# A change to a kernel

A Trainium2 kernel in raw Bass for eight cores. Each change is traced through the code before it is run; then its result is given, and at the end why.

## The inputs

The reference program's inputs, by name, type and shape, before any split over the cores:

~~~text
L0_attn_x: float32 [8, 2048, 1024]
L0_attn_time_decay: float32 [1024]
L0_attn_time_first: float32 [1024]
L0_attn_time_mix_k: float32 [1, 1, 1024]
L0_attn_time_mix_v: float32 [1, 1, 1024]
L0_attn_time_mix_r: float32 [1, 1, 1024]
L0_attn_W_k: float32 [1024, 1024]
L0_attn_W_v: float32 [1024, 1024]
L0_attn_W_r: float32 [1024, 1024]
L0_attn_W_o: float32 [1024, 1024]
L0_ffn_wqkv: float32 [2, 1024, 1536]
L0_ffn_q_scale: float32 [2, 64]
L0_ffn_k_scale: float32 [2, 64]
L0_ffn_wo: float32 [2, 512, 1024]
L0_ffn_ln_g: float32 [2, 1024]
L0_ffn_ln_b: float32 [2, 1024]
L0_ffn_w1: float32 [2, 1024, 5460]
L0_ffn_b1: float32 [2, 5460]
L0_ffn_w2: float32 [2, 2730, 1024]
L0_ffn_b2: float32 [2, 1024]
~~~

## The kernel

This version passes the check below. Parts that the changes do not touch are left out, as marked.

~~~python
import math
import numpy as np
from contextlib import ExitStack
import concourse.bass as bass
import concourse.mybir as mybir
from concourse.bass_utils import run_bass_kernel_spmd
F32 = mybir.dt.float32
BF16 = mybir.dt.bfloat16
AF = mybir.ActivationFunctionType
ALU = mybir.AluOpType
AX = mybir.AxisListType
T = 2048
D = 1024
CH = 8
NCORES = 8
HEADS = 8
DH = 64
INNER = 512
HID = 2730
NJ = 22
NSLOT = 44
WIN = 512
FT = 512
NF = T // FT
NT = T // 128
# ... lines 26 to 31 stand in the diff
    base = (2.0 * i + 0.4 * 64.0) / (1.4 * 64.0)
    t = np.arange(T, dtype=np.float64)
    ang = t[:, None] * inv_freq[None, :]
    power = (t - T // 2) / float(WIN // 2)
    scl = base[None, :] ** power[:, None]
    cos = np.cos(ang)
    sin = np.sin(ang)
    def mk(tabc, tabs):
        cs = np.concatenate([tabc, tabc], 1)
        sn = np.concatenate([-tabs, tabs], 1)
        return cs, sn
    csq, snq = mk(cos * scl * 8.0, sin * scl * 8.0)
    csk, snk = mk(cos / scl, sin / scl)
    rot = np.concatenate([csq, csk, snq, snk], 1)
    rot = np.ascontiguousarray(rot, np.float32)
    cbf = {}
    segsbf = []
    def addbf(name, arr):
        cbf[name] = np.asarray(arr, np.float32)
        segsbf.append(name)
    addbf("ident", np.eye(128, dtype=np.float32))
    a = np.arange(128)[:, None]
    j = np.arange(128)[None, :]
    addbf("maskA", np.where(j >= a, 0.0, NEG))
    addbf("maskB", np.where(j <= a, 0.0, NEG))
    resident = ["ident", "maskA", "maskB"]
    return cbf, segsbf, rot, resident
def _pack(cdict, order):
    offs = {}
    cols = 0
    for nm in order:
        a = cdict[nm].reshape(128, -1)
        offs[nm] = (cols, a.shape[1])
# ... lines 65 to 73 left out
        self.sem = sem
# ... lines 75 to 82 left out
    def at(self, *name):
        return self.table.get(name, 1) if self.dry else self.table[name]
# ... lines 85 to 91 left out
def build(nc):
    dt = lambda nm, shp, k=None: (nc.dram_tensor(nm, shp, F32, kind=k)
                                  if k else nc.dram_tensor(nm, shp, F32)).ap()
    x_h = dt("x", [T, D], "ExternalInput")
    out_h = dt("out", [T, D], "ExternalOutput")
# ... lines 97 to 102 left out
    wkT_h = dt("wkT", [D, D], "ExternalInput")
    wvT_h = dt("wvT", [D, D], "ExternalInput")
    wrT_h = dt("wrT", [D, D], "ExternalInput")
    woT_h = dt("woT", [D, D], "ExternalInput")
    wqkv_h = dt("wqkv", [2, D, 1536], "ExternalInput")
    wof_h = dt("wof", [2, INNER, D], "ExternalInput")
    w1i_h = dt("w1i", [2, D, NSLOT * 128], "ExternalInput")
    w2p_h = dt("w2p", [2, NJ * 128, D], "ExternalInput")
    x1_h = nc.dram_tensor("x1", [T, D], BF16).ap()
    ya_h = dt("ya", [T + 1, D])
    yb_h = dt("yb", [T + 1, D])
    b2r_h = dt("b2r", [2, D], "ExternalInput")
    es = ExitStack()
    with es:
        sem = lambda nm: es.enter_context(nc.semaphore(nm))
        pe_done, dve_done, act_done, pool_done = (
            Done(sem("pe_done")), Done(sem("dve_done")),
            Done(sem("act_done")), Done(sem("pool_done")))
        ENGINES = (pe_done, dve_done, act_done, pool_done)
        smw_in, cbf_in, zero_out = sem("smw_in"), sem("cbf_in"), sem("zero_out")
# ... lines 123 to 132 left out
        ya_out = [[sem(f"ya{l}{k}_out") for k in range(3)] for l in range(2)]
# ... lines 134 to 155 left out
        WK = fsb("WK", [128, CH, D], BF16)
        WV = fsb("WV", [128, CH, D], BF16)
        WR = fsb("WR", [128, CH, D], BF16)
        WO = fsb("WO", [128, CH, D], BF16)
        XA = fsb("XA", [128, 2, D], F32)
        XB = fsb("XB", [128, 2, D], F32)
        HT = fsb("HT", [128, 2, D], BF16)
        H = fsb("H", [128, 2, CH, FT + 2], BF16)
        DX = fsb("DX", [128, CH, FT], BF16)
        XK = fsb("XK", [128, CH, FT], BF16)
        XV = fsb("XV", [128, CH, FT], BF16)
        XR = fsb("XR", [128, CH, FT], BF16)
        WKVR = fsb("WKVR", [128, 2, CH, FT], BF16)
# ... lines 169 to 173 left out
        SG = fsb("SG", [128, 2, 2, FT], BF16)
        RG = fsb("RG", [128, 2, 2, FT], BF16)
        VT = fsb("VT", [128, 2, 2, FT], BF16)
        BB = fsb("BB", [128, 2, FT + 2], BF16)
        AA = fsb("AA", [128, 2, FT + 2], BF16)
        UN = fsb("UN", [128, 2, FT], BF16)
        QD = fsb("QD", [128, 2, FT], F32)
        RQ = fsb("RQ", [128, 2, FT], BF16)
        Z = fsb("Z", [128, 2, D], F32)
        X1T = fsb("X1T", [128, 2, D], BF16)
        CPP = fsb("CPP", [128, CH], F32)
        CBB = fsb("CBB", [128, CH], BF16)
        CAA = fsb("CAA", [128, CH], BF16)
        NU = fsb("NU", [128, CH], F32)
        TM = fsb("TM", [128, 3, CH], F32)
        BS1 = fsb("BS1", [128, 12], F32)
        BS2 = fsb("BS2", [128, 12], F32)
        MV1 = fsb("MV1", [128, NT, 4], F32)
        MV2 = fsb("MV2", [128, 2, 4], F32)
        MV3 = fsb("MV3", [128, 2, 4], F32)
        ZJ = fsb("ZJ", [128, D], BF16)
        PK = front.enter_context(nc.psum_tensor("pk", [128, 2048], F32))
        PR = front.enter_context(nc.psum_tensor("pr", [128, 1024], F32))
        PO = front.enter_context(nc.psum_tensor("po", [128, 1024], F32))
        front.close()
        class Attn:
            def __init__(self, l):
                pa = ExitStack()
                asb = lambda nm, shp, dty: pa.enter_context(
                    nc.sbuf_tensor(nm + f"_l{l}", shp, dty))
                self.WQKV = asb("WQKV", [128, CH, 1536], BF16)
                asb("W1HOLE", [128, 32768], BF16)
                self.WOF = asb("WOF", [128, 4, D], BF16)
# ... lines 207 to 229 stand in the diff
                pa.close()
            def bank(self, b):
                return self.PS[:, 512 * b:512 * b + 512]
            def slot(self, hp):
                return 1536 if hp == 3 else 0
            def score(self, hp):
                return self.PS[:, self.slot(hp):self.slot(hp) + 1280]
            def spare(self, hp):
                o = self.slot(hp) + 1280
                return self.PS[:, o:o + 256].bitcast(BF16)
            def qkv(self, n, i):
                return self.bank(i if n == 0 else 3 + i)
            def wo(self, half):
                return self.bank(3 + half)
            def hqt(self, n):
                return self.bank((2, 5, 7)[n]).bitcast(BF16)
            def qkt(self):
                return self.bank(5).bitcast(BF16)
            def ptr(self):
                return self.bank(6).bitcast(BF16)
            def o(self):
                return self.bank(7)
        class Ffn:
            def __init__(self, l):
                pb = ExitStack()
                bsb = lambda nm, shp, dty: pb.enter_context(
                    nc.sbuf_tensor(nm + f"_l{l}", shp, dty))
                self.W1G = [None] * 6
                for g in (4, 5, 0, 1, 2, 3):
                    self.W1G[g] = bsb(f"W1G{g}", [128, CH, 1024 if g < 5 else 512], BF16)
                self.W2P = bsb("W2P", [128, NJ, 1024], BF16)
                self.HACT = bsb("HACT", [128, NJ, FT], BF16)
                self.HB = bsb("HB", [128, CH, FT], BF16)
                self.ZN = bsb("ZN", [128, 4, D], BF16)
                self.YL = bsb("YL", [128, 2, D], F32)
                self.YS = bsb("YS", [128, 3, D], F32)
                self.B2 = bsb("B2B", [128, D], F32)
                self.GE = bsb("GE", [128, 2, FT], BF16)
                self.X1 = bsb("X1T", [128, 2, D], BF16)
# ... lines 269 to 275 left out
                self.TP = [ps(f"tp{i}", 1024, BF16) for i in range(2)]
                pb.close()
        A, F = [], []
        for l in range(2):
            A.append(Attn(l))
            F.append(Ffn(l))
# ... lines 282 to 307 left out
        def tr_pe(pe, t):
# ... lines 309 to 312 left out
            for c in range(CH):
# ... lines 314 to 316 left out
        def gemm_pe(pe, dst, W, X, oc, *name):
            for kc in range(CH):
                i = pe.matmul(dst, W[:, kc, oc * 128:oc * 128 + 128], X[:, kc, :],
                              start=(kc == 0), stop=(kc == CH - 1))
            i.then_inc(pe_done.sem, pe_done.tick(*name))
        def out_pe(pe, g):
# ... lines 323 to 326 left out
            elif g == 13:
# ... lines 328 to 330 left out
            for half in range(2):
                for kc in range(CH):
                    i = pe.matmul(po(g)[:, 512 * half:512 * half + 512],
                                  WKVR[:, bb % 2, kc, tc * 128:tc * 128 + 128],
                                  WO[:, kc, 512 * half:512 * half + 512],
                                  start=(kc == 0), stop=(kc == CH - 1))
# ... lines 337 to 379 left out
        def hq_pe(pe, l, n):
            R = A[l]
            pe.wait_ge(yt_in[l][n % 4], 32 * (n // 4 + 1))
            for c in range(CH):
                i = pe.transpose(R.hqt(n)[:, c * 128:c * 128 + 128],
                                 R.YT[:, n % 4, c * 128:c * 128 + 128], cbf("ident"))
            i.then_inc(pe_done.sem, pe_done.tick("ht", l, n))
        def hq_half(pe, l, n, half):
            R = A[l]
            pe.wait_ge(yt_in[l][n % 4], 32 * (n // 4 + 1))
            qk_tr(pe, R.spare(1 + half), R.YT[:, n % 4, 512 * half:512 * half + 512])
        def qkv_pe(pe, l, n, w):
            R = A[l]
            if w == 0:
                pe.wait_ge(dve_done.sem, dve_done.at("hq", l, n, 1))
                if n == 2:
                    pe.wait_ge(dve_done.sem, dve_done.at("t2", l, 1, 1))
                    pe.wait_ge(act_done.sem, act_done.at("sq", l, 1, 0))
                elif n > 2:
                    pe.wait_ge(act_done.sem, act_done.at("ex", l, n - 3, 3, 1))
            for kc in range(CH):
                i = pe.matmul(R.qkv(n, w), R.HQ[:, n % 2, kc, :],
                              R.WQKV[:, kc, 512 * w:512 * w + 512],
                              start=(kc == 0), stop=(kc == CH - 1))
# ... lines 404 to 409 left out
        def score_pe(pe, l, n, hp):
            R = A[l]
            S = R.score(hp)
            ch = window(n)
            if hp == 0:
                pe.wait_ge(act_done.sem, act_done.at("kr", l, n))
                pe.wait_ge(act_done.sem, act_done.at("qz", l, n))
                if n:
                    pe.wait_ge(act_done.sem, act_done.at("ex", l, n - 1, 2, 1))
                    if n + 2 < NT:
                        pe.wait_ge(dve_done.sem, dve_done.at("hq", l, n + 2, 1))
                else:
                    pe.wait_ge(dve_done.sem, dve_done.at("t2", l, 0, 1))
                    pe.wait_ge(act_done.sem, act_done.at("sq", l, 0, 0))
                    pe.wait_ge(pool_done.sem, pool_done.at("qz", l, 1))
            elif hp == 1:
                pe.wait_ge(act_done.sem, act_done.at("ex", l, n, 0, 1))
                if n + 3 < NT:
                    hq_half(pe, l, n + 3, 0)
            elif hp == 2:
                pe.wait_ge(act_done.sem, act_done.at("ex", l, n, 1, 1))
# ... lines 431 to 433 left out
            else:
                if n:
                    pe.wait_ge(dve_done.sem, dve_done.at("ya", l, n - 1, 1))
                if n + 1 < NT:
                    pe.wait_ge(act_done.sem, act_done.at("kr", l, n + 1))
                if n == 0:
                    pe.wait_ge(dve_done.sem, dve_done.at("t2", l, 2, 1))
# ... lines 441 to 459 left out
        def ptr_pe(pe, l, n, hp, h):
            R = A[l]
            nk = len(window(n))
            u = 4 * n + hp
            pe.wait_ge(act_done.sem, act_done.at("ex", l, n, hp, h))
            if h:
                pe.wait_ge(act_done.sem, act_done.at("pt", l, n, hp, 0))
            elif u:
# ... lines 468 to 474 left out
            i.then_inc(pe_done.sem, pe_done.tick("tp", l, n, hp, h))
        def pv_pe(pe, l, n, hp):
            R = A[l]
# ... lines 478 to 495 left out
        def ot_pe(pe, l, n):
            R = A[l]
# ... lines 498 to 502 left out
        def qkt_pe(pe, l, n):
            R = A[l]
            if n + 1 < NT:
                pe.wait_ge(act_done.sem, act_done.at("vr", l, n + 1))
            else:
                pe.wait_ge(act_done.sem, act_done.at("ex", l, n - 2, 3, 1))
            pe.wait_ge(pool_done.sem, pool_done.at("qn", l, n))
            qk_tr(pe, R.qkt()[:, 0:512], R.QKB[:, n % 2, 0:512])
            qk_tr(pe, R.qkt()[:, 512:1024], R.QKB[:, n % 2, 512:1024]
                  ).then_inc(pe_done.sem, pe_done.tick("qkt", l, n))
        def wo_pe(pe, l, n, half):
            R = A[l]
            if half == 0:
                pe.wait_ge(act_done.sem, act_done.at("of", l, n))
                if n + 3 < NT:
                    pe.wait_ge(dve_done.sem, dve_done.at("t2", l, n + 3, 1))
                    pe.wait_ge(act_done.sem, act_done.at("sq", l, n + 3, 0))
                else:
                    pe.wait_ge(act_done.sem, act_done.at("ex", l, n if n + 1 == NT else n, 3, 1))
# ... lines 522 to 526 left out
        def attn_pe(pe, l):
            R = A[l]
            for n in range(3):
                if l == 0:
                    if n == 0:
                        pe.wait_ge(dve_done.sem, dve_done.at("dd", NPS - 1))
                    elif n == 1:
# ... lines 534 to 542 left out
            qk_tr(pe, R.ptr()[:, 0:512], R.QKB[:, 0, 0:512])
            qk_tr(pe, R.ptr()[:, 512:1024], R.QKB[:, 0, 512:1024]
                  ).then_inc(pe_done.sem, pe_done.tick("qkt", l, 0))
            score_pe(pe, l, 0, 0)
            for n in range(NT):
                ahead = n + 2 < NT
                if ahead:
                    qkv_pe(pe, l, n + 2, 0)
                if n:
                    pv_pe(pe, l, n - 1, 3)
                ptr_pe(pe, l, n, 0, 0)
                ptr_pe(pe, l, n, 0, 1)
                score_pe(pe, l, n, 1)
                if ahead:
                    qkv_pe(pe, l, n + 2, 1)
                if n:
                    ot_pe(pe, l, n - 1)
                if ahead:
                    qkv_pe(pe, l, n + 2, 2)
                pv_pe(pe, l, n, 0)
                ptr_pe(pe, l, n, 1, 0)
                if n:
                    wo_pe(pe, l, n - 1, 0)
                if n + 1 < NT:
                    qkt_pe(pe, l, n + 1)
                score_pe(pe, l, n, 2)
                ptr_pe(pe, l, n, 1, 1)
                if n:
                    wo_pe(pe, l, n - 1, 1)
                score_pe(pe, l, n, 3)
                ptr_pe(pe, l, n, 2, 0)
                pv_pe(pe, l, n, 1)
                ptr_pe(pe, l, n, 2, 1)
                if n + 1 < NT:
# ... lines 577 to 605 stand in the diff
                    jp = j % 2
                    if fb == 0 and j % 4 == 0:
                        pe.wait_ge(w1_in[l][j // 4], 16)
                    if fb or j >= 2:
                        pe.wait_ge(dve_done.sem,
                                   dve_done.at("hact", l, fb, j - 2) if j >= 2
                                   else dve_done.at("hact", l, fb - 1, NJ - 2 + j))
                    for bank, s_ in ((R.BG[jp], 2 * j + 1), (R.BA[jp], 2 * j)):
                        for kc in range(CH):
                            i = pe.matmul(bank[:],
                                          R.W1G[j // 4][:, kc, s_ % 8 * 128:
                                                        s_ % 8 * 128 + 128],
                                          R.HB[:, kc, :], start=(kc == 0),
                                          stop=(kc == CH - 1))
                        i.then_inc(pe_done.sem,
                                   pe_done.tick("w1g" if s_ % 2 else "w1a", l, fb, j))
                if fb == 0:
                    pe.wait_ge(w2_in[l], 96)
                for tc in range(4):
                    for half in range(2):
                        first = tc == 0 and half == 0
                        if first:
                            pe.wait_ge(dve_done.sem, dve_done.at("hact", l, fb, NJ - 3))
                            if fb:
                                pe.wait_ge(dve_done.sem, dve_done.at("ys", l, fb - 1, 3, 0))
                        elif fb or tc:
                            pe.wait_ge(dve_done.sem,
                                       dve_done.at("ys", l, fb, tc - 1, half) if tc
                                       else dve_done.at("ys", l, fb - 1, 3, 1))
                        for j in range(NJ):
                            if first and j >= NJ - 2:
                                pe.wait_ge(dve_done.sem, dve_done.at("hact", l, fb, j))
                            i = pe.matmul(R.BY[half][:],
                                          R.HACT[:, j, tc * 128:tc * 128 + 128],
                                          R.W2P[:, j, half * 512:half * 512 + 512],
                                          start=(j == 0), stop=(j == NJ - 1))
                        i.then_inc(pe_done.sem, pe_done.tick("w2", l, fb, tc, half))
                    if tc < 2 and fb + 1 < NF:
                        zt_pe(pe, l, fb + 1, tc)
# ... lines 645 to 664 left out
        def z_v(v, g):
# ... lines 666 to 670 left out
            else:
                v.wait_ge(zero_out, 32)
# ... lines 673 to 818 left out
        def hq_v(v, l, n):
            R = A[l]
# ... lines 821 to 823 left out
            v.tensor_copy(R.HQ[:, n % 2, :, :],
                          R.hqt(n).rearrange("p (c n) -> p c n", c=8)
                          ).then_inc(dve_done.sem, dve_done.tick("hq", l, n, 1))
        def hqh_v(v, l, n, half):
            R = A[l]
            v.wait_ge(pe_done.sem, pe_done.at("s", l, n - 3, 1 + half))
            v.tensor_copy(R.HQ[:, n % 2, 4 * half:4 * half + 4, :],
                          R.spare(1 + half).rearrange("p (c n) -> p c n", c=4)
                          ).then_inc(dve_done.sem, dve_done.tick("hq", l, n, half))
        def rope_v(v, l, n, w):
            R = A[l]
            p = n % 2
            qk = R.qkv(n, w).rearrange("p (h d) -> p h d", h=8)
            t1 = R.T1[:, p, 512 * w:512 * w + 512].rearrange("p (h d) -> p h d", h=8)
            t2 = R.T2[:, p, 512 * w:512 * w + 512].rearrange("p (h d) -> p h d", h=8)
            rt = R.RT[:, n // 4 % 2, n % 4, :].rearrange("p (s w d) -> p s w d", s=2, w=2)
# ... lines 840 to 845 left out
            v.tensor_tensor(t1, qk, rt[:, 0, w].unsqueeze(1).to_broadcast([128, 8, 64]),
                            ALU.mult).then_inc(dve_done.sem, dve_done.tick())
            v.tensor_tensor(t2[:, :, 0:32], qk[:, :, 32:64],
                            rt[:, 1, w, 0:32].unsqueeze(1).to_broadcast([128, 8, 32]),
                            ALU.mult).then_inc(dve_done.sem, dve_done.tick())
            v.tensor_tensor(t2[:, :, 32:64], qk[:, :, 0:32],
                            rt[:, 1, w, 32:64].unsqueeze(1).to_broadcast([128, 8, 32]),
                            ALU.mult).then_inc(dve_done.sem, dve_done.tick("t2", l, n, w))
        def ss_v(v, l, n):
            R = A[l]
# ... lines 856 to 858 left out
            v.reduce_sum(R.SS[:, n % 2, :], R.SQ[:].rearrange("p (h d) -> p h d", h=16),
# ... lines 860 to 863 left out
        def max_v(v, l, n, hp):
            R = A[l]
# ... lines 866 to 868 left out
            if u >= 2:
                v.wait_ge(act_done.sem, act_done.at("ex", l, (u - 2) // 4, (u - 2) % 4, 1))
# ... lines 871 to 875 left out
        def pt_v(v, l, n, hp):
            R = A[l]
            nk = 128 * len(window(n))
            u = 4 * n + hp
            v.wait_ge(pe_done.sem, pe_done.at("tp", l, n, hp, 1))
# ... lines 881 to 884 left out
        def on_v(v, l, n):
            R = A[l]
            v.wait_ge(act_done.sem, act_done.at("ex", l, n, 3, 1))
# ... lines 888 to 890 left out
                         ).then_inc(dve_done.sem, dve_done.tick("rc", l, n))
            v.wait_ge(pe_done.sem, pe_done.at("pv", l, n, 3))
            v.wait_ge(dve_done.sem, dve_done.at("rc", l, n))
            v.tensor_tensor(R.OTK[:, n % 2, :].rearrange("p (h d) -> p h d", h=8),
                            R.o().rearrange("p (h d) -> p h d", h=8),
                            R.RC[:, n % 2, :].unsqueeze(2).to_broadcast([128, 8, 64]),
                            ALU.mult
                            ).then_inc(dve_done.sem, dve_done.tick("on", l, n))
        def ya_v(v, l, n, half):
            R = A[l]
            if half == 0:
                v.wait_ge(yr_in[l][n % 3], 16 * (n // 3 + 1))
            v.wait_ge(pe_done.sem, pe_done.at("wo", l, n, half))
            yr = R.YR[:, n % 3, half * 512:half * 512 + 512]
            v.tensor_tensor(yr, yr, R.wo(half), ALU.add
                            ).then_inc(dve_done.sem, dve_done.tick("ya", l, n, half))
        def attn_v(v, l):
            for n in range(3):
                hq_v(v, l, n)
                if n < 2:
                    rope_v(v, l, n, 0)
                    rope_v(v, l, n, 1)
                    ss_v(v, l, n)
            max_v(v, l, 0, 0)
            for n in range(NT):
                ahead = n + 2 < NT
                if n:
                    on_v(v, l, n - 1)
                pt_v(v, l, n, 0)
                if ahead:
                    rope_v(v, l, n + 2, 0)
                max_v(v, l, n, 1)
                if n + 3 < NT:
# ... lines 924 to 929 stand in the diff
                if n + 3 < NT:
                    hqh_v(v, l, n + 3, 1)
                pt_v(v, l, n, 1)
                if n:
                    ya_v(v, l, n - 1, 1)
                max_v(v, l, n, 3)
# ... lines 936 to 945 stand in the diff
            for h in range(2):
                v.wait_ge(dve_done.sem, dve_done.n)
                v.bn_stats(R.BS[:, k, 6 * h:6 * h + 6], src[:, 512 * h:512 * h + 512]
                           ).then_inc(dve_done.sem, dve_done.tick())
            v.wait_ge(dve_done.sem, dve_done.n)
            v.bn_aggr(R.MV[:, k, 0:2], R.BS[:, k, :]
                      ).then_inc(dve_done.sem, dve_done.tick(*name))
        def zs_v(v, l, fb, p):
            R = F[l]
            for k in range(2):
                v.wait_ge(yl_in[l][k], 32 * (2 * fb + p + 1))
                lnstat_v(v, R, R.YL[:, k, :], k, "zv", l, fb, 2 * p + k)
        def zn_v(v, l, fb, p):
            R = F[l]
            v.wait_ge(act_done.sem, act_done.at("zr", l, fb, p))
            if fb:
                v.wait_ge(pe_done.sem, pe_done.at("zt", l, fb - 1, p, 1))
            for k in range(2):
                v.wait_ge(dve_done.sem, dve_done.n)
                v.tensor_scalar(R.ZN[:, 2 * p + k, :], R.YL[:, k, :],
                                R.MV[:, k, 0:1], R.MV[:, k, 2:3],
                                ALU.subtract, ALU.mult
                                ).then_inc(dve_done.sem,
                                           dve_done.tick("zn", l, fb, 2 * p + k))
        def hb_v(v, l, fb, p):
            R = F[l]
            for half in range(2):
                v.wait_ge(pe_done.sem, pe_done.at("zt", l, fb, p, half))
                for cc in range(4):
# ... lines 975 to 992 stand in the diff
                    v.wait_ge(pe_done.sem, pe_done.at("w1a", l, fb, j))
                    v.wait_ge(act_done.sem, act_done.at("gelu", l, fb, j))
                    v.wait_ge(dve_done.sem, dve_done.n)
                    v.scalar_tensor_tensor(R.HACT[:, j, :], R.BA[jp][:],
                                           smw(f"b1i{l}")[:, 2 * j:2 * j + 1],
                                           R.GE[:, jp, :], ALU.add, ALU.mult
                                           ).then_inc(dve_done.sem,
                                                      dve_done.tick("hact", l, fb, j))
                    if fb + 1 < NF and j in (7, 15):
                        zs_v(v, l, fb + 1, j // 8)
                    if fb + 1 < NF and j in (9, 17):
                        zn_v(v, l, fb + 1, j // 8 - 1)
                for tc in range(4):
                    n = 4 * fb + tc
                    for half in range(2):
                        v.wait_ge(pe_done.sem, pe_done.at("w2", l, fb, tc, half))
                        v.wait_ge(pool_done.sem, pool_done.at("yb2", l, n))
                        v.wait_ge(dve_done.sem, dve_done.n)
                        ys = R.YS[:, n % 3, half * 512:half * 512 + 512]
                        v.tensor_tensor(ys, ys, R.BY[half][:], ALU.add
                                        ).then_inc(dve_done.sem,
                                                   dve_done.tick("ys", l, fb, tc, half))
                    if l == 1:
                        lnstat_v(v, R, R.YS[:, n % 3, :], 2 + n % 2, "fv", n)
                    if tc < 2 and fb + 1 < NF:
                        hb_v(v, l, fb + 1, tc)
                    if l == 1:
                        v.wait_ge(act_done.sem, act_done.at("fr", n))
                        v.wait_ge(dve_done.sem, dve_done.n)
                        v.tensor_scalar(R.YS[:, n % 3, :], R.YS[:, n % 3, :],
                                        R.MV[:, 2 + n % 2, 0:1],
                                        R.MV[:, 2 + n % 2, 2:3],
                                        ALU.subtract, ALU.mult
# ... lines 1026 to 1042 left out
        def ht_s(s, t):
# ... lines 1044 to 1048 left out
            s.activation(H[:, b % 2, :, 2 + tc * 128:2 + tc * 128 + 128],
                         rot(rot_t(t)).bitcast(BF16).rearrange("p (c n) -> p c n", c=CH),
                         AF.Copy).then_inc(act_done.sem, act_done.tick("ht", t))
        def sc_s(s, m, b):
# ... lines 1053 to 1055 left out
            for c in range(CH):
# ... lines 1057 to 1099 left out
        def y0_s(s, g):
# ... lines 1101 to 1108 left out
            s.activation(MV3[:, g % 2, 2:3], MV3[:, g % 2, 1:2], AF.Ln,
                         scale=1.0 / D, bias=smw("eps")
# ... lines 1111 to 1159 left out
        def sq_s(s, l, n, w):
            R = A[l]
# ... lines 1162 to 1164 left out
            s.activation(R.SQ[:, 512 * w:512 * w + 512], R.qkv(n, w), AF.Square
                         ).then_inc(act_done.sem, act_done.tick("sq", l, n, w))
        def vr_s2(s, l, n):
            R = A[l]
# ... lines 1169 to 1171 left out
        def rn_s(s, l, n):
            R = A[l]
# ... lines 1174 to 1181 left out
        def qk_src(l, n, o):
            src = (A[l].qkt() if n else A[l].ptr())[:, o:o + 512]
            return src.rearrange("p (c n) -> p c n", c=4)
        def qz_s(s, l, n):
            R = A[l]
# ... lines 1187 to 1191 left out
        def kr_s(s, l, n):
            R = A[l]
# ... lines 1194 to 1196 left out
        def ex_s(s, l, n, hp, h):
            R = A[l]
# ... lines 1199 to 1201 left out
            if h == 0:
                s.wait_ge(dve_done.sem, dve_done.at("nb", l, n, hp))
                if u >= 2:
                    s.wait_ge(pe_done.sem, pe_done.at("tp", l, (u - 2) // 4, (u - 2) % 4, 1))
# ... lines 1206 to 1209 left out
            s.activation(R.PRB[:, u % 2, h, 0:nk], S[:, 640 * h:640 * h + nk],
                         AF.Exp, bias=R.MX[:, u % 2, h:h + 1],
                         accum_out=R.SM[:, n % 2, 2 * hp + h:2 * hp + h + 1]
                         ).then_inc(act_done.sem, act_done.tick("ex", l, n, hp, h))
        def pt_s(s, l, n, hp):
            R = A[l]
            nk = 128 * len(window(n))
            u = 4 * n + hp
            s.wait_ge(pe_done.sem, pe_done.at("tp", l, n, hp, 0))
# ... lines 1219 to 1222 left out
        def of_s(s, l, n):
            R = A[l]
            s.wait_ge(pe_done.sem, pe_done.at("ot", l, n))
            if n >= 2:
                s.wait_ge(pe_done.sem, pe_done.at("wo", l, n - 2, 1))
            s.activation(R.OF[:, n % 2, :, :],
                         R.ptr()[:, 0:512].rearrange("p (c n) -> p c n", c=4), AF.Copy
                         ).then_inc(act_done.sem, act_done.tick("of", l, n))
        def attn_s(s, l):
            for n in range(2):
                sq_s(s, l, n, 0)
                sq_s(s, l, n, 1)
                vr_s2(s, l, n)
                rn_s(s, l, n)
            qz_s(s, l, 0)
            kr_s(s, l, 0)
            for n in range(NT):
                ahead = n + 2 < NT
                ex_s(s, l, n, 0, 0)
                ex_s(s, l, n, 0, 1)
                pt_s(s, l, n, 0)
                if ahead:
                    sq_s(s, l, n + 2, 0)
                    sq_s(s, l, n + 2, 1)
                if n:
                    of_s(s, l, n - 1)
                ex_s(s, l, n, 1, 0)
                if ahead:
                    vr_s2(s, l, n + 2)
                ex_s(s, l, n, 1, 1)
                pt_s(s, l, n, 1)
                if n + 1 < NT:
                    qz_s(s, l, n + 1)
# ... lines 1256 to 1261 stand in the diff
                if ahead:
                    rn_s(s, l, n + 2)
                pt_s(s, l, n, 3)
            of_s(s, l, NT - 1)
        def rstd_s(s, R, k, w, ready, *name):
            s.wait_ge(dve_done.sem, ready)
            s.wait_ge(act_done.sem, act_done.n)
            s.activation(R.MV[:, k:k + w, 2:3], R.MV[:, k:k + w, 1:2], AF.Ln,
                         bias=smw("eps")).then_inc(act_done.sem, act_done.tick())
            s.wait_ge(act_done.sem, act_done.n)
            s.activation(R.MV[:, k:k + w, 2:3], R.MV[:, k:k + w, 2:3], AF.Exp,
# ... lines 1273 to 1280 stand in the diff
                    s.wait_ge(pe_done.sem, pe_done.at("w1g", l, fb, j))
                    if fb or j >= 2:
                        s.wait_ge(dve_done.sem,
                                  dve_done.at("hact", l, fb, j - 2) if j >= 2
                                  else dve_done.at("hact", l, fb - 1, NJ - 2 + j))
                    s.wait_ge(act_done.sem, act_done.n)
                    s.activation(R.GE[:, jp, :], R.BG[jp][:], AF.Gelu,
                                 bias=smw(f"b1i{l}")[:, 2 * j + 1:2 * j + 2]
                                 ).then_inc(act_done.sem,
                                            act_done.tick("gelu", l, fb, j))
                    if fb + 1 < NF and j in (7, 15):
                        p = j // 8
                        rstd_s(s, R, 0, 2, dve_done.at("zv", l, fb + 1, 2 * p + 1),
                               "zr", l, fb + 1, p)
                for tc in range(4 if l == 1 else 0):
                    n = 4 * fb + tc
                    rstd_s(s, R, 2 + n % 2, 1, dve_done.at("fv", n), "fr", n)
        def negmean_g(g, MV, ready, *name):
            g.wait_ge(act_done.sem, ready)
            g.tensor_scalar(MV[:, 3:4], MV[:, 0:1], MV[:, 2:3], -1.0, ALU.mult, ALU.mult
                            ).then_inc(pool_done.sem, pool_done.tick(*name))
        def nz_g(g, q):
            g.wait_ge(dve_done.sem, dve_done.at("m1", q))
            g.wait_ge(pool_done.sem, pool_done.at("n2", q))
            if q >= 2:
                g.wait_ge(act_done.sem, act_done.at("y0", q - 2))
            g.tensor_tensor(MV3[:, q % 2, 0:1], MV2[:, q % 2, 3:4], MV1[:, q, 0:1],
                            ALU.subtract
                            ).then_inc(pool_done.sem, pool_done.tick("nz", q))
        def n3_g(g, q):
            g.wait_ge(act_done.sem, act_done.at("r3", q))
            g.tensor_tensor(MV3[:, q % 2, 3:4], MV3[:, q % 2, 0:1], MV3[:, q % 2, 2:3],
                            ALU.mult
# ... lines 1314 to 1344 left out
        def front_g(g):
# ... lines 1346 to 1363 left out
            for ps in range(NPS + 6):
# ... lines 1365 to 1383 left out
                elif ps == NPS:
# ... lines 1385 to 1387 left out
                elif ps == NPS + 1:
# ... lines 1389 to 1392 left out
                elif ps <= NPS + 3:
# ... lines 1394 to 1399 left out
        def wof_g(g, l):
            g.dma_start(out=A[l].WOF[:], in_=wof_h[l].rearrange("(kc p) o -> p kc o", p=128)
                        ).then_inc(wa_in[l], 16)
        def wa_g(g, l):
            g.dma_start(out=A[l].WQKV[:], in_=wqkv_h[l].rearrange("(c p) o -> p c o", p=128)
# ... lines 1405 to 1407 left out
        def yt_g(g, l, n):
            R = A[l]
            r0 = n * 128
            if l == 0:
# ... lines 1412 to 1414 left out
                else:
                    g.wait_ge(zero_out, 32)
# ... lines 1417 to 1419 left out
            g.dma_start(out=R.YT[:, n % 4, 0:512], in_=ya_h[r0 + 1:r0 + 129, 0:512]
                        ).then_inc(yt_in[l][n % 4], 16)
            g.dma_start(out=R.YT[:, n % 4, 512:1024], in_=ya_h[r0:r0 + 128, 512:1024]
                        ).then_inc(yt_in[l][n % 4], 16)
        def rt_g(g, l, fb):
            R = A[l]
# ... lines 1426 to 1428 left out
            rt = R.RT[:, fb % 2, :, :]
            g.tensor_tensor(rt, rt, R.QKS[:].unsqueeze(1).to_broadcast([128, 4, 256]),
                            ALU.mult
                            ).then_inc(pool_done.sem, pool_done.tick("rt", l, fb))
        def qkb_g(g, l, n):
            R = A[l]
            p = n % 2
            for w in range(2):
                ws = slice(512 * w, 512 * w + 512)
                g.wait_ge(dve_done.sem, dve_done.at("t2", l, n, w))
                g.tensor_tensor(R.T1[:, p, ws], R.T1[:, p, ws], R.T2[:, p, ws], ALU.add
                                ).then_inc(pool_done.sem, pool_done.tick("ka", l, n, w))
        def qkn_g(g, l, n):
            R = A[l]
# ... lines 1443 to 1447 left out
            g.tensor_tensor(R.QKB[:, p, :].rearrange("p (h d) -> p h d", h=16),
                            R.T1[:, p, :].rearrange("p (h d) -> p h d", h=16),
# ... lines 1450 to 1452 left out
        def attn_g(g, l):
            R = A[l]
# ... lines 1455 to 1486 left out
        def w1_g(g, l, i):
            je = min(4 * i + 4, NJ)
            g.dma_start(out=F[l].W1G[i][:],
# ... lines 1490 to 1492 left out
        def yb2_g(g, l, n):
            R = F[l]
# ... lines 1495 to 1497 left out
        def fo_g(g, m):
            R = F[1]
# ... lines 1500 to 1504 left out
        def ffn_g(g, l):
            R = F[l]
# ... lines 1507 to 1535 left out
        def front_y(y):
# ... lines 1537 to 1540 left out
            y.dma_start(out=ya_h[0:1, :], in_=Z[0:1, 1, :]).then_inc(zero_out, 16)
            y.dma_start(out=yb_h[0:1, :], in_=Z[0:1, 1, :]).then_inc(zero_out, 16)
# ... lines 1543 to 1556 left out
                                in_=Z[:, g % 2, :]).then_inc(y0_out[g % 2], 16)
                if ps == NPS + 1:
                    y.wait_ge(dve_done.sem, dve_done.at("wk", NPS - 1))
                    y.wait_ge(act_done.sem, act_done.at("rq", NPS - 1))
                    tables_y(y, 0)
        def yr_y(y, l, n):
            if l == 0:
                y.wait_ge(y0_out[n % 2], 16 * (n // 2 + 1))
            if n >= 3:
                y.wait_ge(ya_out[l][n % 3], 16 * (n // 3))
            y.dma_start(out=A[l].YR[:, n % 3, :],
                        in_=ya_h[1 + n * 128:1 + n * 128 + 128, :]
                        ).then_inc(yr_in[l][n % 3], 16)
        def rt_y(y, l, fb):
            if fb >= 2:
                y.wait_ge(dve_done.sem, dve_done.at("t2", l, 4 * fb - 5, 1))
            y.dma_start(out=A[l].RT[:, fb % 2, :, :],
                        in_=rot_h[fb * FT:fb * FT + FT, :]
                        .rearrange("(t p) c -> p t c", p=128)
                        ).then_inc(rot_in[l][fb % 2], 16)
        def tables_y(y, l):
            y.dma_start(out=A[l].QKS[:], in_=qks_h[l:l + 1, :].to_broadcast([128, 256])
                        ).then_inc(qks_in[l], 16)
            rt_y(y, l, 0)
            rt_y(y, l, 1)
        def attn_y(y, l):
            R = A[l]
            if l:
                y.wait_ge(pe_done.sem, pe_done.at("w2", 0, NF - 1, 3, 1))
                wait_stores(y, yf_out[0], 4 * NF)
                tables_y(y, 1)
            for n in range(3):
                yr_y(y, l, n)
# ... lines 1590 to 1606 stand in the diff
                y.dma_start(out=R.YL[:, tc % 2, 0:512],
                            in_=yb_h[1 + r0:1 + r0 + 128, 0:512]
                            ).then_inc(yl_in[l][tc % 2], 16)
                y.dma_start(out=R.YL[:, tc % 2, 512:1024],
                            in_=yb_h[r0:r0 + 128, 512:1024]
                            ).then_inc(yl_in[l][tc % 2], 16)
        def ys_y(y, l, n):
            R = F[l]
            if n >= 3:
                y.wait_ge(yf_out[l][n % 3], 16 * (n // 3))
            y.dma_start(out=R.YS[:, n % 3, :], in_=yb_h[1 + n * 128:1 + n * 128 + 128, :]
                        ).then_inc(ys_in[l][n % 3], 16)
            if l == 1:
                if n >= 2:
                    y.wait_ge(pool_done.sem, pool_done.at("fo", n - 2))
                y.dma_start(out=R.X1[:, n % 2, :], in_=x1_h[n * 128:n * 128 + 128, :]
                            ).then_inc(x1_in[n % 2], 16)
        def ffn_y(y, l):
            R = F[l]
            y.wait_ge(pe_done.sem, pe_done.at("wo", l, NT - 1, 1))
# ... lines 1627 to 1633 stand in the diff
                if fb + 1 < NF:
                    yl_y(y, l, fb + 1)
                for tc in range(4):
                    n = 4 * fb + tc
                    if n + 2 < 4 * NF:
                        ys_y(y, l, n + 2)
                    if l == 0:
                        y.wait_ge(dve_done.sem, dve_done.at("ys", l, fb, tc, 1))
                        y.dma_start(out=ya_h[1 + n * 128:1 + n * 128 + 128, :],
                                    in_=R.YS[:, n % 3, :]
                                    ).then_inc(yf_out[l][n % 3], 16)
                    else:
                        y.wait_ge(pool_done.sem, pool_done.at("fo", n))
                        y.dma_start(out=out_h[n * 128:n * 128 + 128, :],
                                    in_=R.YS[:, n % 3, :]
                                    ).then_inc(yf_out[l][n % 3], 16)
            if l == 1:
                wait_stores(y, yf_out[1], 4 * NF)
        def tensor_program(pe):
            rwkv_pe(pe)
            for l in range(2):
                attn_pe(pe, l)
                ffn_pe(pe, l)
        def vector_program(v):
            rwkv_v(v)
            for l in range(2):
                attn_v(v, l)
                ffn_v(v, l)
        def scalar_program(s):
            rwkv_s(s)
            for l in range(2):
                attn_s(s, l)
                ffn_s(s, l)
# ... lines 1667 to 1726 left out
def _prep_weights(inp):
# ... lines 1728 to 1739 left out
    w1i = np.zeros((2, D, NSLOT, 128), np.float32)
# ... lines 1741 to 1744 left out
    d["w1i"] = w1i.reshape(2, D, NSLOT * 128)
    w2 = inp["L0_ffn_w2"]
    w2p = np.zeros((2, NJ * 128, D), np.float32)
# ... lines 1748 to 1769 left out
~~~

## The check

Each version is built for the chip and then run in the instruction-level simulator with its race detector on. The run must end, and the outputs must be finite and agree with the reference within bounds. A version can fail by a data race, a semaphore race, a deadlock, NaN or inf, wrong values, a read of memory that it has not written, or a refusal by the build. The simulator fills memory that was never written with NaN and refuses most reads of bytes that still belong to an earlier tile.

## Change 1, to the kernel above

~~~diff
--- before.py
+++ after.py
@@ -26,6 +26,7 @@
 NPS = 4 * NF
 NEG = -1.0e30
 RING = 8
+YRGAP = 128
 def _host_consts():
     i = np.arange(32, dtype=np.float64)
     inv_freq = 1.0 / (10000.0 ** (2.0 * i / 64.0))
@@ -207,23 +208,24 @@
                 self.KR = asb("KR", [128, 4, RING, 128], BF16)
                 self.VR = asb("VR", [128, RING, 512], BF16)
                 self.QZ = asb("QZ", [128, 2, 4, 3, 128], BF16)
-                self.T1 = asb("T1", [128, 2, 1024], F32)
-                self.T2 = asb("T2", [128, 2, 1024], F32)
-                self.SQ = asb("SQ", [128, 1024], F32)
-                self.QKB = asb("QKB", [128, 2, 1024], BF16)
                 self.PRB = asb("PRB", [128, 2, 2, 640], BF16)
                 self.PTB = asb("PTB", [128, 2, 2, 640], BF16)
                 self.OTK = asb("OTK", [128, 2, 512], BF16)
                 self.OF = asb("OF", [128, 2, 4, 128], BF16)
-                self.YT = asb("YT", [128, 4, D], BF16)
-                self.HQ = asb("HQ", [128, 2, CH, 128], BF16)
-                self.RT = asb("RT", [128, 2, 4, 256], F32)
-                self.QKS = asb("QKS", [128, 256], F32)
                 self.SS = asb("SS", [128, 2, 16], F32)
                 self.RN = asb("RN", [128, 4, 16], F32)
                 self.MX = asb("MX", [128, 2, 2], F32)
                 self.SM = asb("SM", [128, 2, 8], F32)
                 self.RC = asb("RC", [128, 2, 8], F32)
+                self.T1 = asb("T1", [128, 2, 1024], F32)
+                self.T2 = asb("T2", [128, 2, 1024], F32)
+                self.SQ = asb("SQ", [128, 1024], F32)
+                self.QKB = asb("QKB", [128, 2, 1024], BF16)
+                self.YT = asb("YT", [128, 4, D], BF16)
+                self.HQ = asb("HQ", [128, 2, CH, 128], BF16)
+                self.RT = asb("RT", [128, 2, 4, 256], F32)
+                self.QKS = asb("QKS", [128, 256], F32)
+                asb("YRGAP", [128, YRGAP], F32)
                 self.YR = asb("YR", [128, 3, D], F32)
                 self.PS = pa.enter_context(
                     nc.psum_tensor(f"psa_l{l}", [128, 4096], F32))
@@ -577,29 +579,38 @@
                     score_pe(pe, l, n + 1, 0)
                 ptr_pe(pe, l, n, 3, 0)
                 pv_pe(pe, l, n, 2)
+                if n + 1 == NT:
+                    zt_pe(pe, l, 0, 0)
                 ptr_pe(pe, l, n, 3, 1)
             pv_pe(pe, l, NT - 1, 3)
+            zt_pe(pe, l, 0, 1)
             ot_pe(pe, l, NT - 1)
             wo_pe(pe, l, NT - 1, 0)
             wo_pe(pe, l, NT - 1, 1)
+        def tp(l, fb, p, half):
+            if fb:
+                return F[l].TP[half][:]
+            return A[l].bank((0, 1, 2, 5)[2 * p + half]).bitcast(BF16)
         def zt_pe(pe, l, fb, p):
             R = F[l]
             pe.wait_ge(dve_done.sem, dve_done.at("zn", l, fb, 2 * p + 1))
             for half in range(2):
-                if fb or p:
+                if fb == 0:
+                    pe.wait_ge(act_done.sem,
+                               act_done.at("ex", l, NT - 1, 3 if p and half else 2, 1))
+                elif fb > 1 or p:
                     pe.wait_ge(dve_done.sem,
                                dve_done.at("hb", l, fb if p else fb - 1, 1 - p, half))
                 for tt in range(2):
                     for cc in range(4):
                         c = half * 4 + cc
                         i = pe.transpose(
-                            R.TP[half][:, cc * 256 + tt * 128:cc * 256 + tt * 128 + 128],
+                            tp(l, fb, p, half)[:, cc * 256 + tt * 128:
+                                               cc * 256 + tt * 128 + 128],
                             R.ZN[:, 2 * p + tt, c * 128:c * 128 + 128], cbf("ident"))
                 i.then_inc(pe_done.sem, pe_done.tick("zt", l, fb, p, half))
         def ffn_pe(pe, l):
             R = F[l]
-            zt_pe(pe, l, 0, 0)
-            zt_pe(pe, l, 0, 1)
             for fb in range(NF):
                 pe.wait_ge(dve_done.sem, dve_done.at("hb", l, fb, 1, 1))
                 for j in range(NJ):
@@ -924,6 +935,8 @@
                     hqh_v(v, l, n + 3, 0)
                 if ahead:
                     rope_v(v, l, n + 2, 1)
+                else:
+                    zs_v(v, l, 0, n + 2 - NT)
                 if n:
                     ya_v(v, l, n - 1, 0)
                 max_v(v, l, n, 2)
@@ -936,10 +949,15 @@
                 pt_v(v, l, n, 2)
                 if ahead:
                     ss_v(v, l, n + 2)
+                if not ahead:
+                    zn_v(v, l, 0, n + 2 - NT)
                 if n + 1 < NT:
                     max_v(v, l, n + 1, 0)
+                else:
+                    hb_v(v, l, 0, 0)
                 pt_v(v, l, n, 3)
             on_v(v, l, NT - 1)
+            hb_v(v, l, 0, 1)
             ya_v(v, l, NT - 1, 0)
             ya_v(v, l, NT - 1, 1)
         def lnstat_v(v, R, src, k, *name):
@@ -975,18 +993,13 @@
                     c = half * 4 + cc
                     v.wait_ge(dve_done.sem, dve_done.n)
                     v.tensor_scalar(R.HB[:, c, p * 256:p * 256 + 256],
-                                    R.TP[half][:, cc * 256:cc * 256 + 256],
+                                    tp(l, fb, p, half)[:, cc * 256:cc * 256 + 256],
                                     smw(f"lng{l}")[:, c:c + 1],
                                     smw(f"lnb{l}")[:, c:c + 1], ALU.mult, ALU.add
                                     ).then_inc(dve_done.sem,
                                                dve_done.tick("hb", l, fb, p, half))
         def ffn_v(v, l):
             R = F[l]
-            for p in range(2):
-                zs_v(v, l, 0, p)
-                zn_v(v, l, 0, p)
-            hb_v(v, l, 0, 0)
-            hb_v(v, l, 0, 1)
             for fb in range(NF):
                 for j in range(NJ):
                     jp = j % 2
@@ -1256,6 +1269,10 @@
                     kr_s(s, l, n + 1)
                 ex_s(s, l, n, 2, 0)
                 ex_s(s, l, n, 2, 1)
+                if not ahead:
+                    p = n + 2 - NT
+                    rstd_s(s, F[l], 0, 2, dve_done.at("zv", l, 0, 2 * p + 1),
+                           "zr", l, 0, p)
                 pt_s(s, l, n, 2)
                 ex_s(s, l, n, 3, 0)
                 ex_s(s, l, n, 3, 1)
@@ -1273,8 +1290,6 @@
                          scale=-0.5).then_inc(act_done.sem, act_done.tick(*name))
         def ffn_s(s, l):
             R = F[l]
-            for p in range(2):
-                rstd_s(s, R, 0, 2, dve_done.at("zv", l, 0, 2 * p + 1), "zr", l, 0, p)
             for fb in range(NF):
                 for j in range(NJ):
                     jp = j % 2
@@ -1590,17 +1605,26 @@
             for n in range(NT):
                 if n % 4 == 3 and n // 4 + 2 < NF:
                     rt_y(y, l, n // 4 + 2)
+                if n == NT - 3:
+                    yl_y(y, l, 0, 0, 2)
+                elif n == NT - 2:
+                    yl_y(y, l, 0, 2, 4)
                 y.wait_ge(dve_done.sem, dve_done.at("ya", l, n, 1))
                 y.dma_start(out=yb_h[1 + n * 128:1 + n * 128 + 128, :],
                             in_=R.YR[:, n % 3, :]
                             ).then_inc(ya_out[l][n % 3], 16)
                 if n + 3 < NT:
                     yr_y(y, l, n + 3)
-        def yl_y(y, l, fb):
+        def yl_y(y, l, fb, t0=0, t1=4):
             R = F[l]
-            for tc in range(4):
+            for tc in range(t0, t1):
                 n = 4 * fb + tc
                 r0 = n * 128
+                if n == 0:
+                    y.wait_ge(zero_out, 32)
+                    y.wait_ge(dve_done.sem, dve_done.at("t2", l, NT - 1, 1))
+                if fb == 0:
+                    y.wait_ge(ya_out[l][n % 3], 16 * (n // 3 + 1))
                 if n >= 2:
                     y.wait_ge(dve_done.sem, dve_done.at(
                         "zn", l, fb if tc >= 2 else fb - 1, (tc - 2) % 4))
@@ -1627,7 +1651,6 @@
             wait_stores(y, ya_out[l], 4 * NF)
             y.dma_start(out=R.B2[:], in_=b2r_h[l:l + 1, :].to_broadcast([128, D])
                         ).then_inc(b2_in[l], 16)
-            yl_y(y, l, 0)
             ys_y(y, l, 0)
             ys_y(y, l, 1)
             for fb in range(NF):
~~~

### Trace

1. Hunks in order.
 - `YRGAP = 128`: a pad size.
 - Attn: T1, T2, SQ, QKB, YT, HQ, RT, QKS move behind RC; a 512-byte pad goes before YR.
 - PE: `zt_pe(l, 0, 0)` and `zt_pe(l, 0, 1)` move into the attention tail. `tp()` puts fb 0 transposes in attention banks 0, 1, 2, 5. New waits on "ex".
 - DVE: `zs_v`, `zn_v`, `hb_v` for fb 0 move into iterations 14, 15 and the tail. `hb_v(v, l, 0, 1)` now precedes both `ya_v(v, l, NT - 1, ...)`.
 - ACT: fb 0 `rstd_s` moves into iterations 14 and 15.
 - Sync queue: `yl_y(l, 0)` splits over n = 13 and n = 14, with new waits on zero_out, "t2" and ya_out.

2. SBUF overlay, bytes from the common start of Attn and Ffn.
 - Attn: WQKV 0, hole 24576, WOF 90112, KR 98304, VR 106496, QZ 114688, PRB 120832, PTB 125952, OTK 131072, OF 133120, small tables 135168. Then T1 135696, T2 143888, SQ 152080, QKB 156176, YT 160272, HQ 168464, RT 172560, QKS 180752, pad 181776, YR 182288 to 194576. Padding may shift this by a few bytes.
 - Ffn: W2P 90112, HACT 135168, HB 157696, ZN 165888, YL 174080, YS 182272, B2 194560, GE, X1.
 - YL ends at 182272, below YR at 182288, so early YL loads touch only RT, QKS and the pad. Ffn's statistics are allocated after X1 or in left-out lines; those declared after X1 lie above YR.

3. Does the YL load overwrite RT or QKS while they are read? `yl_y` at n = 0 waits for `dve_done.at("t2", l, NT - 1, 1)`, the last rotary read of RT. QKS is read by `rt_g`, whose last product feeds that same rope; the rope's own wait is in left-out lines. The printed wait closes the RT part.

4. Does YL read rows of yb that are not yet stored? Tile 0 reads rows 1..128 and 0..127. Row 0 is covered by `zero_out` ≥ 32, and store 0 by ya_out[0] ≥ 16. Tile 1 needs ya_out[1] ≥ 16, tile 2 ya_out[2] ≥ 16, tile 3 ya_out[0] ≥ 32. At y's n = 13, stores 0 to 12 are issued, and `yr_y(15)` already waited for ya_out[0] ≥ 80. Each slot's next store follows a wait for its former one, so no partial count from a different DMA can satisfy these. Closed.

5. Deadlock? At n = 13, y needs t2(15,1), done in DVE iteration 13. DVE iteration 14 then runs zs(0), max(14,2), ya(13,1), pt(14,2), zn(0). ACT's rstd follows ex(14,2,1) and needs only zv. At n = 14, y needs zn(0,0) and zn(0,1) from DVE iteration 14, then loads tiles 2 and 3. DVE iteration 15 takes those in zs(1). PE issues zt(0,0) after pv(15,2) and before ptr(15,3,1). DVE does hb(0,0), then pt(15,3), which frees pv(15,3), then zt(0,1). zn(0,3) precedes all of that. No cycle in the printed lines.

6. Do the new ZN and HB writes hit live attention data? ZN covers the end of YT, HQ and the head of RT. HQ's last reader is qkv(15,2) on PE in iteration 13. DVE has since waited for later PE ticks such as tp(14,2,1), and the Trainium skill's TensorE page states that matmuls complete in program order. HB covers QKB and YT. qkt(15) is in PE iteration 14, and hb(0,0) waits for zt(0,0) in iteration 15. Both are ordered.

7. Are banks 0, 1, 2, 5 free for zt? `score(2)` is columns 0..1279, so banks 0 to 2, freed by ex(15,2,1). `score(3)` is 1536..2815, so banks 3 to 5, freed by ex(15,3,1). zt(0,0) halves use banks 0 and 1, zt(0,1) half 0 bank 2, half 1 bank 5, the last with the wait on hp 3. The operands are bf16, and each 1024-column view fills one bank. Legal and ordered.

8. Which waits go with the moved `hb_v`? `ffn_pe` starts with `pe.wait_ge(dve_done.sem, dve_done.at("hb", l, fb, 1, 1))`. Formerly hb(0,1) came in `ffn_v`, after ya(15,0) and ya(15,1), so that wait also proved that DVE had finished reading banks 3 and 4 (`wo(half)` is `bank(3 + half)`). In the new order DVE runs on_v(15), hb(0,1), ya(15,0), ya(15,1). The tick is now earlier than both ya reads.

9. What follows on PE? Order: zt(0,1), ot(15), wo(15,0), wo(15,1), then ffn_pe. After the hb wait, j = 0 writes BG[0] and BA[0], and j = 1 writes BG[1] and BA[1]. The only guard on reuse is `if fb or j >= 2`, so neither trip waits for a DVE event after hb. `w1_in[l][0]` waits for W1G0, which sits inside W1HOLE; its issue condition is left out, but nothing printed ties it to ya(15). From j = 2 the wait on hact(0) covers ya, which is too late.

10. Do BG or BA include bank 3 or 4? The declarations of BG, BA and BY are left out. The printed one is `self.TP = [ps(f"tp{i}", 1024, BF16) for i in range(2)]`, one bank each, the last of the eight. If the others are pairs declared likewise, the pairs are banks (0,1), (2,3), (4,5) in some order. BY can hold only one pair, and banks 3 and 4 lie in two different pairs. So at least one of BG and BA owns bank 3 or bank 4, under any order of the three pairs. With BG, BA, BY, BA[1] is bank 3.

11. Follow it: DVE's ya(15,0) reads bank 3 after wo(15,0), and ya(15,1) reads bank 4 after wo(15,1). PE, having completed wo(15,1), sees hb already ticked and goes on to w1 of j = 0 and 1. Nothing orders those writes after the ya reads. The skill's PSUM page says TensorE writing and VectorE reading one bank and quadrant at once is a collision error; here the written bytes are also the ones still to be read.

12. Remaining places. TP at fb 1, p 0 has no wait by `elif fb > 1 or p`. If TP is banks 6 and 7, of_s(15) was awaited by wo and on_v(15) precedes hact on DVE, so this is covered. w2's load now covers PRB, PTB, OTK and OF; its waits are left out, though WOF in the same tensor is read until wo(15,1).

13. Weighing: the moved loads, transposes and rstd are ordered by printed waits. The fault is the lost order between ya(15) reads of banks 3 and 4 and the first w1 matmuls. It is met in layer 0's hand-over, before any wrong output. Only the unseen bank order or a load condition could remove it. The forecast is a data race on PSUM.

Verdict before the run: it fails with a data race (chance of passing: 14 in 100).

### Result

The version failed with a data race.

~~~text
PsumBankConflict: PSUM bank conflict (core 0): PE WRITE(bg1_l0) and the earlier DVE READ(psa_l0) both use PSUM bank 3, partitions 0-31, and nothing orders them: the earlier instruction is DVE instruction #832 and engine PE is only synchronized with DVE instructions through #831.
Prior Instruction I-14621 : DVE TensorTensor out=[dt.float32@YR_l0_set:[[3072, 128], [1, 512]]] in=[dt.float32@YR_l0_set:[[3072, 128], [1, 512]], dt.float32@psa_l0_set+1536:[[4096, 128], [1, 512]]] op=AluOpType.add  update:S[dve_done]++1
Current Instruction I-4567 :  PE Matmult out=[dt.float32@bg1_l0_set:[[512, 128], [1, 512]]] in=[dt.bfloat16@HB_l0_set:[[4096, 128], [1, 512]], dt.bfloat16@W1G0_l0_set+384:[[8192, 128], [1, 128]]] start_tensor_calc=True stop_tensor_calc=False tile_size=(128, 128) tile_position=(0, 0) 
~~~

## Trying a fix

Steps 8 to 11 found this: DVE #832 is `ya_v(v, l, NT - 1, 0)` reading bank 3, `#831` is the last "hb" tick of pair 1, and bank 3's new owner is `bg1`, not BA[1]. PE needs the "ya" tick of half 1 before `ffn_pe`, which covers bank 4 too.

~~~diff
--- before.py
+++ after.py
@@ -612,4 +612,5 @@
         def ffn_pe(pe, l):
             R = F[l]
+            pe.wait_ge(dve_done.sem, dve_done.at("ya", l, NT - 1, 1))
             for fb in range(NF):
                 pe.wait_ge(dve_done.sem, dve_done.at("hb", l, fb, 1, 1))
~~~

The added wait puts both last `ya_v` reads before every w1 matmul, in both layers, and keeps the early loads and transposes. It cannot cycle by the printed lines: `ya_v` needs only "wo" ticks issued before `ffn_pe` and YR loads issued earlier. The space total is unchanged. The remaining risk is a second fault behind the first, in the left-out waits of the w2 load or in the SBUF overlay; the printed order makes that unlikely. Chance of passing: 86 in 100.

The patched version passed the check.

The run confirms that the wait closes the reported race and that no second fault showed in the check; the patched version was not run on a chip. It is a real edge, in both layers, and undoes no part of the change. It adds some order beyond the reported pair, since j = 0 also waits for both ya adds. The order before the change did the same, and whether j = 0 needs it rests on the left-out owner of bank 4.

## Why change 1 failed

The rule is that a PE write to a reused PSUM bank must be ordered after every earlier read of that bank, in the same quadrant, by another engine. Here the last reader is DVE, so PE must wait, directly or through another engine's wait, for the tick of that read or for a later DVE tick. Before the change `ffn_v` ran `hb_v(v, l, 0, 1)` after both ya adds, so the hb wait covered those reads by DVE order alone.

This comes from the code and the message. The PSUM page says that a TensorE write and a VectorE read in one bank and quadrant at the same time raise an error and that such a read returns wrong data, so a chip is exposed as well. PE runs j = 0 first, and how often the two would overlap was not run.

The trace in hindsight. The trace's forecast was right. Steps 8 and 9 decided it, and both hold. The byte layout of step 2, the ya_out counts of step 4 (16, 16, 16, 32 and 80) and the banks of step 7 recount correctly.

Step 10 rested on left-out declarations. Its trial order, "BA[1] is bank 3", is not the kernel's. The argument from pairs needed no such order.

The message shows the conflict at j = 1 alone; whether j = 0 writes bank 4 rests on the left-out order of the banks. The closures in steps 3 to 7 and the doubts of step 12 met no objection in the patched version.

To carry over. When a change moves a producer earlier on its engine, list every wait on that producer's tick and find the accesses that used to come before the tick and now come after it, here the PSUM reads before a bank is reused. Each that a waiter relied on needs another order.
